# A change to a kernel

A Trainium2 kernel in raw Bass. Each change is traced through the code before it is run; then its result is given, and at the end why.

## The inputs

From the reference program:

~~~python
kernel_name = 'mk_seq_preln_d4_jaxref_r8_07a5ff'
~~~

The reference program's inputs, by name, type and shape:

~~~text
L0_attn_x: float32 [16, 256, 128]
L0_attn_Wqkv: float32 [384, 128]
L0_attn_Wproj: float32 [128, 128]
L0_attn_bproj: float32 [128]
L0_ffn_w_gate: int32 [384, 128]
L0_ffn_w_up: int32 [384, 128]
L0_ffn_w_down: int32 [128, 384]
L1_attn_Wqkv: float32 [128, 384]
L1_attn_bqkv: float32 [384]
L1_attn_Wout: float32 [128, 128]
L1_attn_bout: float32 [128]
L1_ffn_router_w: float32 [16, 128]
L1_ffn_correction_bias: float32 [16]
L1_ffn_gate_w: float32 [16, 128, 32]
L1_ffn_up_w: float32 [16, 128, 32]
L1_ffn_down_w: float32 [16, 32, 128]
L1_ffn_shared_gate_w: float32 [256, 128]
L1_ffn_shared_up_w: float32 [256, 128]
L1_ffn_shared_down_w: float32 [128, 256]
L2_attn_in_proj_w: float32 [128, 128]
L2_attn_conv_w: float32 [128, 1, 4]
L2_attn_conv_b: float32 [128]
L2_attn_W_q: float32 [128, 128]
L2_attn_W_k: float32 [128, 128]
L2_attn_W_v: float32 [128, 128]
L2_attn_W_alpha: float32 [128, 128]
L2_attn_b_alpha: float32 [128]
L2_attn_W_beta: float32 [128, 128]
L2_attn_b_beta: float32 [128]
L2_attn_out_proj_w: float32 [128, 128]
L2_ffn_W1: float32 [512, 128]
L2_ffn_b1: float32 [512]
L2_ffn_W2: float32 [128, 512]
L2_ffn_b2: float32 [128]
L3_attn_Wr: float32 [128, 2]
L3_attn_br: float32 [2]
L3_attn_step_bias: float32 [3]
L3_attn_ln1_g: float32 [128]
L3_attn_ln1_b: float32 [128]
L3_attn_ln2_g: float32 [128]
L3_attn_ln2_b: float32 [128]
L3_attn_ls1: float32 [128]
L3_attn_ls2: float32 [128]
L3_attn_Wqkv: float32 [128, 384]
L3_attn_Wout: float32 [128, 128]
L3_attn_Wgate: float32 [128, 128]
L3_attn_Win_ssm: float32 [128, 256]
L3_attn_conv_w: float32 [128, 1, 4]
L3_attn_conv_b: float32 [128]
L3_attn_Wout_ssm: float32 [128, 128]
L3_attn_Wg: float32 [128, 8]
L3_attn_W1: float32 [8, 128, 256]
L3_attn_W2: float32 [8, 256, 128]
L3_attn_W3: float32 [8, 128, 256]
L3_ffn_router_kernel_DE: float32 [128, 8]
L3_ffn_kernel_gating_EDF: float32 [8, 128, 256]
L3_ffn_kernel_up_EDF: float32 [8, 128, 256]
L3_ffn_kernel_down_EFD: float32 [8, 256, 128]
~~~

## The kernel

This version passes the check below. Parts that the changes do not touch are left out, as marked.

~~~python
from contextlib import ExitStack
import numpy as np
import concourse.bass as bass
from concourse import mybir
F32 = mybir.dt.float32
F32R = mybir.dt.float32r
BF16 = mybir.dt.bfloat16
I32 = mybir.dt.int32
ALU = mybir.AluOpType
ACT = mybir.ActivationFunctionType
AX = mybir.AxisListType
P = 128
BATCH, T, C = 16, 256, 128
TILES = BATCH * T // P
BLK = 512
NBLK = BATCH * T // BLK
# ... lines 17 to 37 left out
class Signal:
    def __init__(self, sem, per, base):
        self.sem, self.per, self.base = sem, per, base
    def at(self, it, k=None):
        return self.base + it * self.per + (self.per if k is None else k)
def begun(it):
    return not isinstance(it, int) or it > 0
def over(eng, n, body):
    body(0)
    with eng.Fori(1, n) as it:
        body(it)
def over_late(eng, n, body, late):
    body(0, lambda: None)
    with eng.Fori(1, n) as it:
        body(it, lambda: late(it - 1))
    late(n - 1)
class Kernel:
    def __init__(self, nc, ctx, dram):
# ... lines 56 to 59 left out
        self.ps = ctx.enter_context(nc.psum_tensor("ps", [P, 8, 512], F32))
        self.X = self.sb("X", [P, TILES, C])
        self.XT = self.sb("XT", [P, TILES * P])
# ... lines 63 to 65 left out
        self.scr2 = self.sb("scr2", [P, 9728])
# ... lines 67 to 70 left out
        at = 4096
        for name in ("l0", "l1a", "l1f"):
# ... lines 73 to 77 left out
        self.alloc_pack("l3m", self.scr2[:, 0:width["l3m"]])
# ... lines 79 to 81 left out
        self.stats = self.sb("stats", [P, 4, 6])
# ... lines 83 to 89 left out
        self.arrive = {n: self.sem("arrive_" + n) for n in
                       ("x", "const", "mask", "l0", "wint", "l1a", "l1f", "l2a", "l2f", "l3a", "l3m", "l3f")}
        self.stored = self.sem("stored")
        self.phase_end = self.sem("phase_end")
    def sb(self, name, shape, dt=F32):
        return self.ctx.enter_context(self.nc.sbuf_tensor(name, shape, dt))
    def sem(self, name):
        self.nsem += 1
        return self.ctx.enter_context(self.nc.semaphore(name))
    def signals(self, blocks, **per):
        found = {}
        for name, n in per.items():
            if name not in self.events:
                self.events[name] = [self.sem(name), 1 if name in PRIMED else 0]
            sem, base = self.events[name]
            found[name] = Signal(sem, n, base)
            self.events[name][1] = base + n * blocks
        return found
    def alloc_pack(self, name, ap):
        at, views = 0, {}
# ... lines 110 to 114 left out
    def carve(self, *shapes, base=None):
        out, at = [], 0
        base = self.scr if base is None else base
        for s in shapes:
            n = int(np.prod(s))
            v = base[:, at:at + n]
# ... lines 121 to 128 left out
        assert at <= base.shape[1], (at, base.shape)
        return out
    def step(self, pool):
        pool.tensor_tensor(self.neghalf[:, 62:63], self.neghalf[:, 60:61], self.neghalf[:, 61:62], ALU.add)
        pool.drain()
    def add_phase(self, **engines):
        self.phases.append(engines)
    def run(self, eng, name):
        for n, ph in enumerate(self.phases):
            if name in ph:
                ph[name](eng)
            if n < len(self.phases) - 1:
                eng.drain().then_inc(self.phase_end, 1)
                eng.wait_ge(self.phase_end, 5 * (n + 1))
def bc(ap, shape):
    return ap.broadcast_to(shape)
class Norm:
    def __init__(self, k, tiles, bank, router=None, tail_t=None, scale=None, shift=None, src=None):
        self.k, self.J, self.bank, self.router, self.tail_t = k, tiles, bank, router, tail_t
        self.scale, self.shift, self.src = scale, shift, src
        self.e = k.signals(TILES // tiles, var_ready=1, rstd_ready=1, xn_ready=1, turned=1, xt_ready=1,
                           **(dict(kept=1, logits_ready=1, logits_read=1) if router is not None else {}))
    def rows(self, it, j):
        return self.k.X[:, it * self.J + j, :] if self.src is None else self.src(it * self.J + j)
    def stats(self, dve, it):
        k, nc = self.k, self.k.nc
        for j in range(self.J):
            dve.bn_stats(k.stats[:, j, :], self.rows(it, j))
        dve.drain()
        for j in range(self.J):
            dve.bn_aggr(k.mv[:, j, :], k.stats[:, j, :])
        dve.drain()
        if begun(it):
            dve.wait_ge(self.e["rstd_ready"].sem, self.e["rstd_ready"].at(it - 1))
        dve.tensor_scalar_add(k.vare[:, 0:self.J], k.mv[:, 0:self.J, 1], LN_EPS).then_inc(self.e["var_ready"].sem, 1)
    def normalise(self, dve, it):
        k = self.k
        dve.wait_ge(self.e["rstd_ready"].sem, self.e["rstd_ready"].at(it))
        if begun(it):
            dve.wait_ge(self.e["turned"].sem, self.e["turned"].at(it - 1))
        for j in range(self.J):
            ins = dve.tensor_scalar(k.xn[:, j, :], self.rows(it, j), k.mv[:, j, 0:1], k.rstd[:, j:j + 1],
                                    ALU.subtract, ALU.mult)
        ins.then_inc(self.e["xn_ready"].sem, 1)
    def dve(self, dve, it):
        self.stats(dve, it)
        self.normalise(dve, it)
    def pool_rstd(self, pool, it):
        k = self.k
        pool.wait_ge(self.e["var_ready"].sem, self.e["var_ready"].at(it))
        if begun(it):
# ... lines 180 to 182 left out
    def pool_keep(self, pool, it):
        k = self.k
        pool.wait_ge(self.e["xt_ready"].sem, self.e["xt_ready"].at(it))
        k.step(pool)
        pool.tensor_copy(k.XT[:, bass.ts(it, self.J * P)], self.tail_t).then_inc(self.e["kept"].sem, 1)
    def pool(self, pool, it):
        self.pool_rstd(pool, it)
        if self.router is not None:
            self.pool_keep(pool, it)
    def pe(self, pe, it):
        k = self.k
        pe.wait_ge(self.e["xn_ready"].sem, self.e["xn_ready"].at(it))
        if begun(it):
            pe.wait_ge(self.e["xt_ready"].sem, self.e["xt_ready"].at(it - 1))
        for j in range(self.J):
            ins = pe.transpose(k.ps[:, self.bank, j * P:(j + 1) * P], k.xn[:, j, :], k.w["const"]["ident"])
        ins.then_inc(self.e["turned"].sem, 1)
    def pe_route(self, pe, it):
        k = self.k
        pe.wait_ge(self.e["xt_ready"].sem, self.e["xt_ready"].at(it))
        if begun(it):
# ... lines 204 to 209 left out
    def act(self, act, it):
        k = self.k
        act.wait_ge(self.e["turned"].sem, self.e["turned"].at(it))
        src = k.ps[:, self.bank, 0:self.J * P]
        if self.router is not None:
            if begun(it):
                act.wait_ge(self.e["kept"].sem, self.e["kept"].at(it - 1))
            if begun(it):
                act.wait_ge(self.e["logits_ready"].sem, self.e["logits_ready"].at(it - 1))
            dst = self.tail_t
        else:
            dst = k.XT[:, bass.ts(it, self.J * P)]
        if self.scale is None:
            act.activation(dst, src, ACT.Copy).then_inc(self.e["xt_ready"].sem, 1)
        else:
            act.activation(dst, src, ACT.Identity, bias=self.shift, scale=self.scale).then_inc(self.e["xt_ready"].sem, 1)
    def act_route(self, act, it):
        k = self.k
        n = self.router.shape[1]
        act.wait_ge(self.e["logits_ready"].sem, self.e["logits_ready"].at(it))
        for j in range(self.J):
            ins = act.activation(k.logits[:, it * self.J + j, 0:n], k.ps[:, self.bank, j * n:(j + 1) * n], ACT.Copy)
        ins.then_inc(self.e["logits_read"].sem, 1)
def phase_setup(k):
    nc = k.nc
    ln = Norm(k, 4, 0)
    def sp(sp):
        for name in ("const", "l0"):
            sp.dma_start(k.wload[name], k.dram[name]).then_inc(k.arrive[name], 16)
        sp.dma_start(k.X[:, :, :], k.dram["x"]).then_inc(k.arrive["x"], 16)
        sp.dma_start(k.wint, k.dram["wint"]).then_inc(k.arrive["wint"], 16)
        sp.dma_start(k.mpack[:, :], k.dram["mask"]).then_inc(k.arrive["mask"], 16)
        for name in ("l1a", "l1f", "l2a", "l2f", "l3a"):
            sp.dma_start(k.wload[name], k.dram[name]).then_inc(k.arrive[name], 16)
    def pool(pool):
        for name in PRIMED:
            pool.sem_inc(k.events[name][0], 1)
        pool.memset(k.neghalf[:, :], -0.5)
        pool.drain()
        over(pool, NBLK, lambda it: ln.pool(pool, it))
        pool.wait_ge(k.arrive["wint"], 16)
        pool.tensor_copy(k.wl0f, k.wint)
        pool.drain()
        pool.tensor_scalar(k.wl0f, k.wl0f, 1.0 / 127.0, None, ALU.mult)
        pool.drain()
    def dve(dve):
        dve.wait_ge(k.arrive["x"], 16)
        over(dve, NBLK, lambda it: ln.dve(dve, it))
        dve.wait_ge(k.arrive["const"], 16)
    def act(act):
        over(act, NBLK, lambda it: ln.act(act, it))
    def pe(pe):
        pe.wait_ge(k.arrive["const"], 16)
        over(pe, NBLK, lambda it: ln.pe(pe, it))
# ... lines 264 to 388 stand in the diff
    nc, ps = k.nc, k.ps
    outs = chunks // per_y
    routed_sig = dict(spread=routed, spread_read=routed) if routed else {}
    gated = b1 is None
    e = k.signals(NBLK, gu_ready=chunks, h_ready=chunks, down_done=chunks, y_read=outs, rows_done=1,
                  **(dict(act_ready=chunks) if gated else {}), **routed_sig)
    sil, hT, acc, hu, tmp = k.carve((2, 512), (2, 512), (4, 128), (512,), (4, 128))
    gate, up, down = w
    read, normed, turned, routes = (1, 4, 6, 8) if outs > 1 else (-1, 1, 2, 4)
    def pe(pe):
        if pre:
            pre(pe)
        def gu(it, c):
            if c >= 2:
                pe.wait_ge(e["h_ready"].sem, e["h_ready"].at(it, c - 1))
            else:
                if begun(it):
                    pe.wait_ge(e["h_ready"].sem, e["h_ready"].at(it - 1, chunks - 1 + c))
            if c < routed:
                if c:
                    pe.wait_ge(e["spread_read"].sem, e["spread_read"].at(it, c))
                else:
                    if begun(it):
                        pe.wait_ge(e["spread_read"].sem, e["spread_read"].at(it - 1))
            x = k.XT[:, bass.ts(it, BLK)]
            s = 2 * (c % 2)
            ins = pe.matmul(ps[:, s, :], gate[:, c * P:(c + 1) * P], x, start=True, stop=True)
            if gated:
                ins = pe.matmul(ps[:, s + 1, :], up[:, c * P:(c + 1) * P], x, start=True, stop=True)
            ins.then_inc(e["gu_ready"].sem, 1)
            if c < routed:
                pe.matmul(ps[:, 6, :], k.w["const"]["sel16"][0:16, c * P:(c + 1) * P],
                          comb_t[0:16, bass.ts(it, BLK)], start=True, stop=True).then_inc(e["spread"].sem, 1)
        def dn(it, c):
            y = c // per_y
            pe.wait_ge(e["h_ready"].sem, e["h_ready"].at(it, c + 1))
            if c % per_y == 0:
                if y >= 2:
                    pe.wait_ge(e["y_read"].sem, e["y_read"].at(it, y - 1))
                else:
                    if begun(it):
                        pe.wait_ge(e["y_read"].sem, e["y_read"].at(it - 1, outs - 1 + y if outs > 1 else 1))
            for j in range(4):
                ins = pe.matmul(ps[:, 4 + y % 2, j * P:(j + 1) * P], hT[:, c % 2, j * P:(j + 1) * P],
                                down[:, c * P:(c + 1) * P], start=(c % per_y == 0 and j == 0),
                                stop=(c % per_y == per_y - 1), skip_group_check=True)
            ins.then_inc(e["down_done"].sem, 1)
        def body(it, late):
            gu(it, 0)
            gu(it, 1)
            dn(it, 0)
            for c in range(2, chunks):
                gu(it, c)
                dn(it, c - 1)
                if c == turned:
                    late(0)
                if c == routes:
                    late(1)
            dn(it, chunks - 1)
        def late(it, stage):
            if ln and stage == 0:
                ln.pe(pe, it)
            if ln and stage == 1 and ln.router is not None:
                ln.pe_route(pe, it)
        over_staged(pe, NBLK, body, late, 2)
    def act(act):
        def one(it, c):
            act.wait_ge(e["gu_ready"].sem, e["gu_ready"].at(it, c + 1))
            if gated:
                if c >= 2:
                    act.wait_ge(e["h_ready"].sem, e["h_ready"].at(it, c - 1))
                else:
                    if begun(it):
                        act.wait_ge(e["h_ready"].sem, e["h_ready"].at(it - 1, chunks - 1 + c))
                act.activation(sil[:, c % 2, :], ps[:, 2 * (c % 2), :], func).then_inc(e["act_ready"].sem, 1)
            else:
                if c >= 2:
                    act.wait_ge(e["down_done"].sem, e["down_done"].at(it, c - 1))
                else:
                    if begun(it):
                        act.wait_ge(e["down_done"].sem, e["down_done"].at(it - 1, chunks - 1 + c))
                act.activation(hT[:, c % 2, :], ps[:, 2 * (c % 2), :], func, bias=b1[:, c:c + 1]).then_inc(e["h_ready"].sem, 1)
        def body(it, late):
            one(it, 0)
            one(it, 1)
            for c in range(2, chunks):
                one(it, c)
                if c == turned:
                    late(0)
                if c == routes:
                    late(1)
        def late(it, stage):
            if ln and stage == 0:
                ln.act(act, it)
            if ln and stage == 1 and ln.router is not None:
                ln.act_route(act, it)
        over_staged(act, NBLK, body, late, 2)
    def dve(dve):
# ... lines 487 to 497 left out
        def body(it, late):
            if read < 0:
                late(0)
            for c in range(chunks):
                if gated:
# ... lines 503 to 505 left out
                    else:
                        if begun(it):
# ... lines 508 to 520 left out
                if c == read:
                    late(0)
                if c == read + 1:
# ... lines 524 to 526 left out
        def late(it, stage):
            if stage == 0:
# ... lines 529 to 532 left out
                finish(dve, it, acc, tmp, e)
                dve.drain().then_inc(e["rows_done"].sem, 1)
            if stage == 1 and ln:
                ln.stats(dve, it)
            if stage == 2 and ln:
                ln.normalise(dve, it)
        if consts:
            consts.dve(dve)
        over_staged(dve, NBLK, body, late, 3)
    def pool(pool):
        if ln:
            over(pool, NBLK, lambda it: ln.pool(pool, it))
        if consts:
            consts.pool(pool)
    k.add_phase(pe=pe, act=act, dve=dve, pool=pool,
                **({"sp": store(e)} if store else {"sp": consts.sp} if consts else {}))
def tiles4(ap):
    return ap.rearrange("p (j c) -> p j c", c=P)
def row4(ap, n=4):
    return ap.rearrange("p (a c) -> p a c", a=1).broadcast_to([P, n, ap.shape[1]])
def pick_first_max(dve, v, code, work, picked):
    top, eq = work
    n, m = v.shape[1], v.shape[2]
    dve.tensor_reduce(top[:, 0:n], v, AX.X, ALU.max)
    dve.drain()
    dve.tensor_tensor(eq, v, spread_last(top[:, 0:n], m), ALU.is_equal)
    dve.drain()
    dve.tensor_tensor(eq, eq, row4(code, n), ALU.mult)
    dve.drain()
    dve.tensor_reduce(top[:, n:2 * n], eq, AX.X, ALU.max)
    dve.drain()
    dve.tensor_tensor(picked, eq, spread_last(top[:, n:2 * n], m), ALU.is_equal)
    dve.drain()
    dve.tensor_scalar(eq, picked, -BIG, None, ALU.mult)
    dve.drain()
    dve.tensor_tensor(v, v, eq, ALU.add)
    dve.drain()
def spread_last(ap, m):
    return ap.rearrange("p (n a) -> p n a", a=1).broadcast_to([P, ap.shape[1], m])
def phase_route_groups(k, comb_t):
    nc, ps, cst, w = k.nc, k.ps, k.w["const"], k.w["l1f"]
    e = k.signals(1, bounded=1, score_exp=1, combined=1)
    t = k.signals(NBLK, staged=1, comb_turned=1, comb_kept=1)
    expn, score, sb, eq, picked, sel, top, gs, g1, g2, geq, stage = k.carve(
        (32, 16), (32, 16), (32, 16), (32, 16), (32, 16), (32, 16), (256,), (32, 4), (32, 4), (32, 4), (32, 4), (4, 16))
    def act(act):
        act.wait_ge(e["bounded"].sem, e["bounded"].at(0))
        act.activation(expn, expn, ACT.Exp, scale=-1.0).then_inc(e["score_exp"].sem, 1)
        def body(it):
            act.wait_ge(t["comb_turned"].sem, t["comb_turned"].at(it))
            act.activation(comb_t[0:16, bass.ts(it, BLK)], ps[0:16, 0, :], ACT.Copy).then_inc(t["comb_kept"].sem, 1)
        over(act, NBLK, body)
    def pe(pe):
        pe.wait_ge(e["combined"].sem, e["combined"].at(0))
        def body(it):
            pe.wait_ge(t["staged"].sem, t["staged"].at(it))
            if begun(it):
                pe.wait_ge(t["comb_kept"].sem, t["comb_kept"].at(it - 1))
            for j in range(4):
                ins = pe.transpose(ps[0:16, 0, j * P:(j + 1) * P], stage[:, j, :], cst["ident"])
            ins.then_inc(t["comb_turned"].sem, 1)
        over(pe, NBLK, body)
    def pool(pool):
        pool.wait_ge(e["combined"].sem, e["combined"].at(0))
        def body(it):
            if begun(it):
                pool.wait_ge(t["comb_turned"].sem, t["comb_turned"].at(it - 1))
            k.step(pool)
            pool.tensor_copy(stage, k.combine[:, bass.ts(it, 4), :]).then_inc(t["staged"].sem, 1)
        over(pool, NBLK, body)
    def dve(dve):
        dve.wait_ge(k.arrive["l1f"], 16)
# ... lines 605 to 608 left out
        dve.reciprocal(score, expn)
# ... lines 610 to 612 left out
        four = lambda ap: ap.rearrange("p n (g m) -> p (n g) m", m=4)
# ... lines 614 to 645 left out
def phase_route_two(k, renormalise):
    cst = k.w["const"]
    e = k.signals(1, shifted=1, prob_exp=1)
    v, p, eq, picked, sel, top, pair = k.carve((32, 8), (32, 8), (32, 8), (32, 8), (32, 8), (128,), (2, 32))
# ... lines 650 to 652 left out
    def act(act):
        act.wait_ge(e["shifted"].sem, e["shifted"].at(0))
        act.activation(v, v, ACT.Exp).then_inc(e["prob_exp"].sem, 1)
        if soft:
            act.wait_ge(s["gap_ready"].sem, s["gap_ready"].at(0))
            act.activation(pair[:, 0, :], pair[:, 0, :], ACT.Exp).then_inc(s["gap_exp"].sem, 1)
# ... lines 659 to 705 left out
def over_staged(eng, n, body, late, stages):
    body(0, lambda stage: None)
    with eng.Fori(1, n) as it:
        body(it, lambda stage: late(it - 1, stage))
    for stage in range(stages):
        late(n - 1, stage)
# ... lines 712 to 716 left out
        (2, 4, 256), (2, 4, 256), (2, 4, 256), (2, 256), (2, 2, 4, 32), (2, 2, 128), base=k.scr_r))
class AttentionConstants:
# ... lines 719 to 721 left out
    def sp(self, sp):
        k, w, e = self.k, self.w, self.e
        wo, bqk = attention_buffers(k)[3], attention_buffers(k)[6]
        sp.wait_ge(k.arrive[self.name], 16)
        if self.biased:
            for n, src in enumerate(("bq", "bk")):
                for r in range(4):
                    for g in range(4):
                        at = 64 * (g // 2) + 16 * r + g % 2
                        sp.dma_start(bqk[at:at + 15:2, n:n + 1], w[src][32 * g:32 * g + 8, r:r + 1]).then_inc(
# ... lines 732 to 735 left out
    def pool(self, pool):
# ... lines 737 to 739 left out
        pool.wait_ge(k.arrive[self.name], 16)
# ... lines 741 to 745 left out
        for n, src in enumerate(("wq", "wk")):
            four = w[src].rearrange("p (r h g s d) -> p h r d g s", r=4, h=2, g=2, s=4)
# ... lines 748 to 761 left out
    def dve(self, dve):
# ... lines 763 to 766 left out
        dve.wait_ge(k.arrive["const"], 16)
# ... lines 768 to 778 left out
        if self.biased:
            dve.wait_ge(k.arrive[self.name], 16)
# ... lines 781 to 785 left out
    for it in range(n):
        body(it, (lambda stage: late(it - 1, stage)) if it else (lambda stage: None))
    for stage in range(stages):
        late(n - 1, stage)
def phase_attention(k, name, w, biased, causal, finish, ln):
    nc, ps, cst = k.nc, k.ps, k.w["const"]
# ... lines 792 to 795 left out
    PT, on, oT, tmp = k.carve((2, 4, 512), (2, 128), (256,), (2, 128), base=k.scr)
# ... lines 797 to 820 left out
    def pool(pool):
        def combined(c, half):
# ... lines 823 to 830 left out
            four = n.rearrange("p q (a c) -> p q a c", a=1).broadcast_to([P, 2, 4, 8])
# ... lines 832 to 843 left out
    def pe(pe):
        pe.wait_ge(k.arrive["mask"], 16)
        pe.wait_ge(k.arrive["l1f"], 16)
# ... lines 847 to 914 left out
        def turn_values(c):
# ... lines 916 to 922 left out
            ins.then_inc(e["o_turned"].sem, 1)
# ... lines 924 to 928 left out
        def project(c):
# ... lines 930 to 935 left out
            if has(c - 4):
                pe.wait_ge(ln.e["xt_ready"].sem, ln.e["xt_ready"].at(c - 4))
# ... lines 938 to 941 left out
        def turn_maxima(c, half):
            pe.wait_ge(e["comb_ready"].sem, e["comb_ready"].at(c, half + 1))
            if half:
                if has(c + 2):
                    pe.wait_ge(e["qk_split"].sem, e["qk_split"].at(c + 2))
                if has(c - 2):
                    pe.wait_ge(ln.e["xt_ready"].sem, ln.e["xt_ready"].at(c - 2))
                pe.wait_ge(e["v_kept"].sem, e["v_kept"].at(c))
            else:
                if has(c - 2):
                    pe.wait_ge(e["proj_read"].sem, e["proj_read"].at(c - 2))
# ... lines 953 to 962 left out
        def project_out(c):
# ... lines 964 to 966 left out
            ins.then_inc(e["proj_ready"].sem, 1)
        def project_values(c):
# ... lines 969 to 971 left out
            ins.then_inc(e["v_ready"].sem, 1)
        def route(c):
            pe.wait_ge(ln.e["xt_ready"].sem, ln.e["xt_ready"].at(c))
# ... lines 975 to 1011 left out
    def act(act):
        def exponentials(b, s):
# ... lines 1014 to 1019 left out
            act.activation(PT[:, g % 2, 2 * x:2 * x + 2, :], ps[:, 4:6, :],
                           ACT.Exp).then_inc(e["prob_ready"].sem, 1)
# ... lines 1022 to 1029 left out
        def keep_maxima(c, half):
            act.wait_ge(e["mt_turned"].sem, e["mt_turned"].at(c, half + 1))
            if half == 0:
                act.wait_ge(e["v_ready"].sem, e["v_ready"].at(c))
# ... lines 1034 to 1037 left out
            act.activation(mt[:, half, :], ps[:, 7, 0:256], ACT.Copy).then_inc(e["mt_kept"].sem, 1)
        def keep_values(c):
            act.wait_ge(e["v_ready"].sem, e["v_ready"].at(c))
# ... lines 1041 to 1046 left out
        def keep_sums(c):
            act.wait_ge(e["pv_done"].sem, e["pv_done"].at(c))
            if has(c - 1):
                act.wait_ge(e["o_turned"].sem, e["o_turned"].at(c - 1))
            act.activation(ob, ps[:, 6, :], ACT.Copy).then_inc(e["o_kept"].sem, 1)
        def keep_heads(c):
            act.wait_ge(e["heads_turned"].sem, e["heads_turned"].at(c))
            if has(c - 1):
                act.wait_ge(e["proj_ready"].sem, e["proj_ready"].at(c - 1))
# ... lines 1056 to 1060 left out
        def keep_logits(c):
            act.wait_ge(ln.e["logits_ready"].sem, ln.e["logits_ready"].at(c))
            n = ln.router.shape[1]
            act.activation(k.logits[:, 2 * c:2 * c + 2, 0:n], ps[:, 7, 256:256 + 2 * n].rearrange("p (j n) -> p j n", n=n),
                           ACT.Copy).then_inc(ln.e["logits_read"].sem, 1)
# ... lines 1066 to 1085 left out
    def dve(dve):
        def maxima(c, p):
# ... lines 1088 to 1091 left out
            blocks = 4 if causal else 2
# ... lines 1093 to 1108 left out
        def normalised(c):
            dve.wait_ge(e["o_turned"].sem, e["o_turned"].at(c))
# ... lines 1111 to 1121 left out
        for b, s in steps:
# ... lines 1123 to 1128 left out
            if s == 5 and has(b - 1):
                dve.wait_ge(e["proj_ready"].sem, e["proj_ready"].at(b - 1))
# ... lines 1131 to 1143 left out
def phase_delta_inputs(k, qkv, alpha, beta):
    nc, ps, w = k.nc, k.ps, k.w["l2a"]
# ... lines 1146 to 1149 left out
    def pe(pe):
        pe.wait_ge(k.arrive["l2a"], 16)
        def body(it, late):
            if begun(it):
                pe.wait_ge(e["conv_ready"].sem, e["conv_ready"].at(it - 1))
            pe.matmul(ps[:, 0, :], w["win"], k.XT[:, bass.ts(it, BLK)], start=True,
                      stop=True).then_inc(e["xp_ready"].sem, 1)
            late()
# ... lines 1158 to 1167 left out
    def act(act):
        def body(it, late):
            act.wait_ge(e["conv_ready"].sem, e["conv_ready"].at(it))
            act.activation(sg, c, ACT.Sigmoid).then_inc(e["conv_gate"].sem, 1)
            late()
        def late(it):
            act.wait_ge(e["five_ready"].sem, e["five_ready"].at(it))
            act.activation(sq, ps[:, 1:5, 0:256], ACT.Square).then_inc(e["squares"].sem, 1)
            act.wait_ge(e["gates_ready"].sem, e["gates_ready"].at(it))
            act.activation(gz, gz, ACT.Sigmoid).then_inc(e["gates_kept"].sem, 1)
        over_late(act, NBLK, body, late)
    def pool(pool):
        pool.memset(rn[:, :, 4:6], 1.0)
        pool.drain()
        def body(it):
            pool.wait_ge(e["norms_ready"].sem, e["norms_ready"].at(it))
            pool.tensor_tensor(rn[:, :, 0:4], n2, k.neghalf[:, 0:16].rearrange("p (a b) -> p a b", b=4), ALU.pow).then_inc(e["inverse_norms"].sem, 1)
        over(pool, NBLK, body)
    def dve(dve):
        dve.wait_ge(k.arrive["l2a"], 16)
        def body(it, late):
            dve.wait_ge(e["xp_ready"].sem, e["xp_ready"].at(it))
            conv_taps(dve, two(c), two(ps[:, 0, :]), w["cw"], w["cb"])
            dve.drain().then_inc(e["conv_ready"].sem, 1)
            late()
            dve.wait_ge(e["conv_gate"].sem, e["conv_gate"].at(it))
            dve.tensor_tensor(xc, c, sg, ALU.mult).then_inc(e["xc_ready"].sem, 1)
            dve.drain()
        def late(it):
# ... lines 1197 to 1199 left out
            dve.tensor_tensor(gz[:, 0], ps[:, 1:5, 384:512], row4(w["ba"]), ALU.add).then_inc(e["gates_ready"].sem, 1)
# ... lines 1201 to 1221 left out
def phase_decays(k, alpha, la, gam):
    ps, cst = k.ps, k.w["const"]
# ... lines 1224 to 1226 left out
    def act(act):
        act.wait_ge(e["clamped"].sem, e["clamped"].at(0))
        act.activation(la, alpha, ACT.Ln).then_inc(e["logs"].sem, 1)
        act.wait_ge(e["log_sums"].sem, e["log_sums"].at(0))
        act.activation(gam, ps[:, 0, 0:128].rearrange("p (a b) -> p a b", a=2), ACT.Exp)
    def pe(pe):
        pe.wait_ge(e["logs"].sem, e["logs"].at(0))
        flat = la.rearrange("p t h -> p (t h)")
        pe.matmul(ps[:, 0, 0:64], cst["upinc"], flat, start=True, stop=True)
        pe.matmul(ps[:, 0, 64:128], cst["gt"], flat, start=True, stop=True).then_inc(e["log_sums"].sem, 1)
    k.add_phase(dve=dve, act=act, pe=pe)
def phase_delta_rule(k, qkv, beta, la, gam):
    nc, ps, cst, w = k.nc, k.ps, k.w["const"], k.w["l2a"]
# ... lines 1240 to 1245 left out
    ln = Norm(k, 4, 7)
    slu, ratio, fade, kqo = k.carve((8, 128), (8, 128), (8, 128), (2, 2, 384))
    tri, Y0, XY, T1, XTm, levels, first, eye, U, S, R, oT, wkt, dim = k.carve(
        (2, 8, 256), (8, 64), (2, 2, 4, 64), (8, 64), (8, 128), (5, 64), (64,), (64,), (4, 128), (2, 128), (2, 128),
        (512,), (2, 128), (2, 128), base=k.scr2)
# ... lines 1251 to 1261 left out
    def tl(it):
        return slice(4 * it, 4 * it + 4)
# ... lines 1264 to 1271 left out
    def there(it):
        return 0 <= it < NBLK
    def wait(eng, name, it, n=None):
        if there(it):
            eng.wait_ge(e[name].sem, e[name].at(it, n))
    def pool(pool):
# ... lines 1278 to 1280 left out
        def window(it):
# ... lines 1282 to 1299 left out
            if there(a):
                wait(pool, "ratio_sum", a - 1)
                logs = la[:, tl(a), :].rearrange("p t h -> p (t h)")
                pool.tensor_tensor(slu, row4(cst["upinc"], 8), spread_last(logs, P), ALU.mult).then_inc(e["sums_ready"].sem, 1)
# ... lines 1304 to 1306 left out
        for it in range(-2, NBLK + 2):
            window(it)
    def pe(pe):
        pe.transpose(ps[:, 7, 0:P], cst["lvl"][:, 0:P], cst["ident"]).then_inc(masks[1], 1)
# ... lines 1311 to 1339 left out
        def small(out, left, right, start, pos, stop=False):
# ... lines 1341 to 1416 left out
        def state(v):
            wait(pe, "u0_kept", v)
            wait(pe, "wkt_ready", v)
            if there(v - 2):
                pe.wait_ge(ln.e["xt_ready"].sem, ln.e["xt_ready"].at(v - 2))
# ... lines 1422 to 1447 left out
        def project(v):
            wait(pe, "oT_kept", v)
            for t in range(4):
                ins = pe.matmul(ps[:, 6, t * P:(t + 1) * P], oT[:, t * P:(t + 1) * P], w["wout"], start=True, stop=True)
            ins.then_inc(e["out_ready"].sem, 1)
# ... lines 1453 to 1496 left out
        for it in range(-1, NBLK + 2):
            window(it)
    def act(act):
        def four(bank, n, rows):
            return ps[rows, bank, 256 * n:256 * n + 256].rearrange("p (n c) -> p n c", c=64)
# ... lines 1502 to 1513 left out
        def keep_corner(it, hf):
            wait(act, "corner_ready", it, hf + 1)
            act.activation(XTm[parts[0], units(hf), 64:128], four(2 * hf, 0, parts[0]),
                           ACT.Copy).then_inc(e["corner_kept"].sem, 1)
        def ratios(a, c):
            wait(act, "ratio_sum", a, c + 1)
            wait(act, "tri_kept", a - 1)
            act.activation(ratio[:, units(c)].rearrange("p u c -> p (u c)"), ps[:, 4 + c, :],
                           ACT.Exp).then_inc(e["ratio_exp"].sem, 1)
        def keep_qk(a, t):
# ... lines 1524 to 1529 left out
            act.activation(turned(a, t), ps[:, 4 + t % 2, 0:n], ACT.Copy).then_inc(e["qk_kept"].sem, 1)
        def keep_values(v, c):
            name = "u%d_" % c
            wait(act, name + "ready", v)
            if c == 0:
                wait(act, "o_ready", v - 1)
            act.activation(chunk(U, c), tiles4(ps[:, 6 + c, 0:256]), ACT.Copy).then_inc(e[name + "kept"].sem, 1)
        def keep_outputs(v):
            wait(act, "o_ready", v)
            wait(act, "out_ready", v - 1)
            act.activation(oT, ps[:, 6, :], ACT.Copy).then_inc(e["oT_kept"].sem, 1)
# ... lines 1541 to 1573 left out
        for it in range(-1, NBLK + 3):
            window(it)
    def dve(dve):
# ... lines 1577 to 1580 left out
            dve.tensor_copy(eye[parts[a], :], cst["ident"][parts[a], c])
# ... lines 1582 to 1611 left out
        def seeds(a):
# ... lines 1613 to 1618 left out
            dve.tensor_tensor(Y0, Y0, row4(eye, 8), ALU.add).then_inc(e["seed_ready"].sem, 1)
        def keep_state(v):
            wait(dve, "s_ready", v)
            wait(dve, "carry_ready", v - 1)
            dve.tensor_tensor(S, tiles4(ps[:, 7, 0:256]), row4(cst["bd64"], 2), ALU.mult).then_inc(e["s_kept"].sem, 1)
        def carried(v):
# ... lines 1625 to 1628 left out
            dve.tensor_tensor(R, chunk(qkv[:, tl(v), 256:384], 1), R, ALU.add).then_inc(e["rhs_ready"].sem, 1)
        def subtract_rows(v):
            wait(dve, "out_ready", v)
            xb = k.X[:, tl(v), :]
# ... lines 1633 to 1662 left out
        for it in range(-1, NBLK + 2):
            window(it)
    k.add_phase(pe=pe, act=act, dve=dve, pool=pool)
def phase_ternary(k, names):
    ps, cst, w = k.ps, k.w["const"], k.w["l2f"]
    e = k.signals(len(names), abs_rows=1, abs_sum=1)
    ones, part, s, t = k.carve((128,), (2,), (4,), (512,))
    magic = 1.5 * 2.0 ** 23
    def pe(pe):
        for n in range(len(names)):
            pe.wait_ge(e["abs_rows"].sem, e["abs_rows"].at(n))
            pe.matmul(ps[:, 0, 2 * n:2 * n + 1], ones, part[:, n:n + 1], start=True, stop=True).then_inc(e["abs_sum"].sem, 1)
    def dve(dve):
        dve.wait_ge(k.arrive["l2f"], 16)
# ... lines 1677 to 1697 left out
def phase_mix_inputs(k, xp, ssm, gate, wsum, rest):
    nc, ps, w, cst = k.nc, k.ps, k.w["l3a"], k.w["const"]
    e = k.signals(NBLK, xs_ready=1, xz_ready=1, nat_in=1, z_gate=1, g_gate=1, r_biased=1, r_kept=1,
                  conv_ready=1, conv_gate=1, ssm_in=1, ssm_out=1, ssm_read=1, gg_used=1)
    xs, c, sg, zg, u, gg, r, al, hl, tm = k.carve(
        (512,), (512,), (512,), (512,), (512,), (4, 128), (4, 4), (4, 1), (3, 4), (4, 4))
    def pool(pool):
        def body(it):
            if begun(it):
                pool.wait_ge(e["nat_in"].sem, e["nat_in"].at(it - 1))
            k.step(pool)
            pool.tensor_copy(xs, k.XT[:, bass.ts(it, BLK)]).then_inc(e["xs_ready"].sem, 1)
        over(pool, NBLK, body)
    def pe(pe):
        def body(it, late):
# ... lines 1713 to 1718 left out
            pe.wait_ge(e["xs_ready"].sem, e["xs_ready"].at(it))
# ... lines 1720 to 1724 left out
        def late(it):
            pe.wait_ge(e["ssm_in"].sem, e["ssm_in"].at(it))
            for j in range(4):
                ins = pe.matmul(ps[:, 4, j * P:(j + 1) * P], u[:, j * P:(j + 1) * P], w["wssm"], start=True, stop=True)
            ins.then_inc(e["ssm_out"].sem, 1)
        over_late(pe, NBLK, body, late)
    def act(act):
        def body(it):
# ... lines 1733 to 1737 left out
            act.activation(gg, tiles4(ps[:, 2, :]), ACT.Sigmoid).then_inc(e["g_gate"].sem, 1)
# ... lines 1739 to 1779 left out
        def late(it):
            dve.wait_ge(e["ssm_out"].sem, e["ssm_out"].at(it))
            for j in range(4):
                ins = dve.tensor_scalar(ssm[:, it * 4 + j, :], ps[:, 4, j * P:(j + 1) * P],
                                        rest[:, bass.ds(it * 4 + j, 1)], None, ALU.mult)
            ins.then_inc(e["ssm_read"].sem, 1)
        over_late(dve, NBLK, body, late)
    k.add_phase(pe=pe, act=act, pool=pool, dve=dve)
def eight_layers(nc, dram):
    with ExitStack() as ctx:
        k = Kernel(nc, ctx, dram)
        region = lambda at, n: k.region[:, at:at + n * TILES].rearrange("p (t c) -> p t c", t=TILES)
        X = k.X
        phase_setup(k)
        phase_linear_attention(k)
        def add_y(bias=None):
            def finish(dve, it, acc, tmp, e):
                y = tiles4(k.ps[:, 4, :])
                xb = X[:, bass.ts(it, 4), :]
# ... lines 1799 to 1809 left out
        def add_attention(dve, it, y, tmp, e):
            dve.tensor_tensor(tmp, y, row4(k.w["l1a"]["bout"], 2), ALU.add).then_inc(e["proj_read"].sem, 1)
            dve.drain()
            xb = X[:, bass.ts(it, 2), :]
# ... lines 1814 to 1832 left out
        def load_experts(sp):
            sp.dma_start(k.wload["l3m"], dram["l3m"]).then_inc(k.arrive["l3m"], 16)
# ... lines 1835 to 1839 left out
        def blend(dve, it, y, tmp, e):
            tl = bass.ts(it, 2)
            dve.tensor_tensor(tmp, y, gate[:, tl, :], ALU.mult).then_inc(e["proj_read"].sem, 1)
# ... lines 1843 to 1849 left out
        phase_attention(k, "l3a", w, False, False, blend,
                        Norm(k, 2, 7, router=w["wg"], tail_t=tail_t, scale=w["g2"], shift=w["be2"],
                             src=lambda t: xp[:, t, :]))
# ... lines 1853 to 1864 left out
        def experts_here(pe):
            pe.wait_ge(k.arrive["l3m"], 16)
            pe.wait_ge(k.arrive["l3f"], 16)
        def late_load(sp):
            sp.dma_start(k.wload["l3f"], dram["l3f"]).then_inc(k.arrive["l3f"], 16)
# ... lines 1870 to 1874 left out
        def last(dve, it, acc, tmp, e):
            xb = X[:, bass.ts(it, 4), :]
            dve.tensor_tensor(xb, xb, acc, ALU.add)
            dve.drain()
        def store(e):
            def sp(sp):
                def body(it):
                    sp.wait_ge(e["rows_done"].sem, e["rows_done"].at(it))
                    sp.dma_start(dram["out"][:, bass.ts(it, 4), :], X[:, bass.ts(it, 4), :]).then_inc(k.stored, 16)
# ... lines 1884 to 1903 left out
def phase_twice_normed(k, xp, consts):
    first = k.signals(NBLK, var1_ready=1, rstd1_ready=1)
    w = k.w["l3a"]
    ln = Norm(k, 4, 7, scale=w["g1"], shift=w["be1"], src=lambda t: xp[:, t, :])
    def dve(dve):
        def body(it):
# ... lines 1910 to 1923 left out
            xb = k.X[:, bass.ts(it, 4), :]
# ... lines 1925 to 1928 left out
    def pool(pool):
        def body(it):
            pool.wait_ge(first["var1_ready"].sem, first["var1_ready"].at(it))
            if begun(it):
                pool.wait_ge(ln.e["xn_ready"].sem, ln.e["xn_ready"].at(it - 1))
            pool.tensor_tensor(k.rstd[:, :], k.vare[:, :], k.neghalf[:, 0:4], ALU.pow).then_inc(first["rstd1_ready"].sem, 1)
            ln.pool(pool, it)
        over(pool, NBLK, body)
        consts.pool(pool)
    def act(act):
        act.wait_ge(k.arrive["l3a"], 16)
        over(act, NBLK, lambda it: ln.act(act, it))
    def pe(pe):
        over(pe, NBLK, lambda it: ln.pe(pe, it))
# ... lines 1943 to 1974 left out
def layout(x):
# ... lines 1976 to 1998 left out
    w["l3a"] = dict(wr=g(n + "Wr"), br=rows(g(n + "br")), sb=rows(g(n + "step_bias")),
# ... lines 2000 to 2002 left out
                    wq=heads_four(qkv[:, 0:128]), wk=heads_four(qkv[:, 128:256]), wv=qkv[:, 256:384],
# ... lines 2004 to 2029 left out
~~~

## The check

Each version is built for the chip and then run in the instruction-level simulator with its race detector on. The run must end, and the outputs must be finite and agree with the reference within bounds. A version can fail by a data race, a semaphore race, a deadlock, NaN or inf, wrong values, a read of memory that it has not written, or a refusal by the build. The simulator fills memory that was never written with NaN and refuses most reads of bytes that still belong to an earlier tile. The race detector takes semaphore waits and drains, with what follows from them, as order. Queue order serves between TensorE's matmuls and transposes, except in the row-tile case below; on another engine it does not order a compute instruction's write after an earlier compute instruction's read, whatever the distance. It also counts as data races, when nothing orders them, two engines on one PSUM bank and 32-partition quadrant, reads included; two matmuls from different row tiles of one tiling mode into one bank and quadrant; and two Pool instructions in which different Q7 cores both read or both write the same 16 partitions, the cores being counted from each operand's start partition. A wait on an engine's compute instruction covers its earlier compute instructions. Most reads of SBUF or PSUM bytes last written under another tensor's name are refused, padding included.

## Change 1, to the kernel above

~~~diff
--- before.py
+++ after.py
@@ -264,125 +264,158 @@
     k.add_phase(sp=sp, pool=pool, dve=dve, act=act, pe=pe)
 def phase_linear_attention(k):
     nc, ps, w, cst = k.nc, k.ps, k.w["l0"], k.w["const"]
-    e = k.signals(NBLK, xs_ready=1, q_ready=1, kv_ready=1, neg_ready=2, exp_ready=2, phi_ready=1, v_ready=1,
-                  prod_ready=1, bd_ready=1, out_ready=1, norm_ready=1, proj_ready=1, proj_read=1)
-    ln = Norm(k, 4, 7)
-    xs, qneg, kneg, phq, phk, vb, bd, ksb, rden, oT, tmp = k.carve(
-        (512,), (512,), (4, 128), (512,), (4, 128), (4, 129), (2, 128), (2, 128), (512,), (512,), (4, 128),
-        base=k.scr2)
-    def kpart(lo):
-        return ps[:, 1:3, :].rearrange("p b (t c) -> p b t c", c=256)[:, :, :, lo:lo + 128]
-    def four(ap):
-        return ap.rearrange("p (b t) c -> p b t c", b=2)
+    e = k.signals(NBLK, bias_added=1, q_ready=1, kv_ready=1, q_read=1, k_read=1, v_ready=1, phq_ready=1, phk_ready=1,
+                  prod_ready=1, bd_ready=1, out_ready=1, norm_ready=1, o_turned=1, oT_kept=1, proj_ready=1, proj_read=1)
+    ln = Norm(k, 4, 6)
+    eq, rq, ek, rk, phq, phk, vb, bd, den, o, oT = k.carve(
+        (512,), (512,), (512,), (512,), (2, 512), (4, 128), (4, 129), (2, 144), (4, 16), (4, 128), (512,), base=k.scr2)
+    ones_set = k.sem("ones_set")
+    heads16 = cst["bd8"].rearrange("p (h d) -> p h d", d=8)[:, :, 0]
+    def tl(it):
+        return slice(4 * it, 4 * it + 4)
+    def cols(it):
+        return slice(BLK * it, BLK * it + BLK)
+    def there(it):
+        return 0 <= it < NBLK
+    def wait(eng, name, it):
+        if there(it):
+            eng.wait_ge(e[name].sem, e[name].at(it))
     def pool(pool):
-        pool.memset(vb[:, :, 128:129], 1.0)
-        def body(it, late):
-            if begun(it):
-                pool.wait_ge(e["kv_ready"].sem, e["kv_ready"].at(it - 1))
-            k.step(pool)
-            pool.tensor_copy(xs, k.XT[:, bass.ts(it, BLK)]).then_inc(e["xs_ready"].sem, 1)
-            late()
-        over_late(pool, NBLK, body, lambda it: ln.pool(pool, it))
+        pool.memset(vb[:, :, 128:129], 1.0).then_inc(ones_set, 1)
+        pool.wait_ge(k.arrive["l0"], 16)
+        for it in range(NBLK):
+            pool.tensor_tensor(k.X[:, tl(it), :], k.X[:, tl(it), :], row4(w["bproj"]), ALU.add).then_inc(
+                e["bias_added"].sem, 1)
+        for it in range(NBLK):
+            ln.pool(pool, it)
     def pe(pe):
         pe.wait_ge(k.arrive["l0"], 16)
-        def body(it, late):
-            if begun(it):
-                pe.wait_ge(e["phi_ready"].sem, e["phi_ready"].at(it - 1))
-            pe.matmul(ps[:, 0, :], w["wq"], k.XT[:, bass.ts(it, BLK)], start=True, stop=True).then_inc(e["q_ready"].sem, 1)
-            pe.wait_ge(e["xs_ready"].sem, e["xs_ready"].at(it))
-            for j in range(4):
-                ins = pe.matmul(ps[:, 1 + j // 2, (j % 2) * 256:(j % 2) * 256 + 256], xs[:, j * P:(j + 1) * P],
-                                w["wkv"], start=True, stop=True)
-            ins.then_inc(e["kv_ready"].sem, 1)
-            late(0)
-            pe.wait_ge(e["phi_ready"].sem, e["phi_ready"].at(it))
-            pe.wait_ge(e["v_ready"].sem, e["v_ready"].at(it))
-            for b in range(2):
+        pe.wait_ge(ones_set, 1)
+        def sums(b):
+            wait(pe, "phk_ready", b)
+            wait(pe, "v_ready", b)
+            wait(pe, "bd_ready", b - 1)
+            for s in range(2):
                 for j in range(2):
-                    ins = pe.matmul(ps[:, 3, b * 256:b * 256 + 129], phk[:, 2 * b + j, :], vb[:, 2 * b + j, :],
+                    ins = pe.matmul(ps[:, 3, s * 256:s * 256 + 129], phk[:, 2 * s + j, :], vb[:, 2 * s + j, :],
                                     start=(j == 0), stop=(j == 1))
             ins.then_inc(e["prod_ready"].sem, 1)
-            late(1)
-            late(2)
-        def late(it, stage):
-            if stage == 0:
-                pe.wait_ge(e["bd_ready"].sem, e["bd_ready"].at(it))
-                for b in range(2):
-                    pe.matmul(ps[:, 4, b * 256:(b + 1) * 256], bd[:, b, :], phq[:, b * 256:(b + 1) * 256],
-                              start=True, stop=True)
-                    ins = pe.matmul(ps[:, 5, b * 256:(b + 1) * 256], ksb[:, b, :], phq[:, b * 256:(b + 1) * 256],
-                                    start=True, stop=True)
-                ins.then_inc(e["out_ready"].sem, 1)
-            if stage == 1:
-                pe.wait_ge(e["norm_ready"].sem, e["norm_ready"].at(it))
-                if begun(it):
-                    pe.wait_ge(e["proj_read"].sem, e["proj_read"].at(it - 1))
-                for j in range(4):
-                    ins = pe.matmul(ps[:, 6, j * P:(j + 1) * P], oT[:, j * P:(j + 1) * P], w["wproj"], start=True, stop=True)
-                ins.then_inc(e["proj_ready"].sem, 1)
-            if stage == 2:
-                ln.pe(pe, it)
-        over_staged(pe, NBLK, body, late, 3)
+        def queries(a):
+            wait(pe, "q_read", a - 1)
+            pe.matmul(ps[:, 0, :], w["wq"], k.XT[:, cols(a)], start=True, stop=True).then_inc(e["q_ready"].sem, 1)
+        def keys_values(a):
+            wait(pe, "v_ready", a - 1)
+            for j in range(4):
+                ins = pe.matmul(ps[:, 1 + j // 2, (j % 2) * 256:(j % 2) * 256 + 256],
+                                k.XT[:, BLK * a + j * P:BLK * a + j * P + P], w["wkv"], start=True, stop=True)
+            ins.then_inc(e["kv_ready"].sem, 1)
+        def uses(b):
+            wait(pe, "bd_ready", b)
+            wait(pe, "phq_ready", b)
+            wait(pe, "norm_ready", b - 1)
+            for j in range(4):
+                ins = pe.matmul(ps[:, 4 + j // 2, (j % 2) * 256:(j % 2) * 256 + 144], phq[:, b % 2, j * P:(j + 1) * P],
+                                bd[:, j // 2, :], start=True, stop=True)
+            ins.then_inc(e["out_ready"].sem, 1)
+        def turn(c):
+            wait(pe, "norm_ready", c)
+            if there(c - 2):
+                pe.wait_ge(ln.e["xt_ready"].sem, ln.e["xt_ready"].at(c - 2))
+            for j in range(4):
+                ins = pe.transpose(ps[:, 6, j * P:(j + 1) * P], o[:, j, :], cst["ident"])
+            ins.then_inc(e["o_turned"].sem, 1)
+        def project(c):
+            wait(pe, "oT_kept", c)
+            wait(pe, "proj_read", c - 1)
+            for j in range(4):
+                ins = pe.matmul(ps[:, 7, j * P:(j + 1) * P], oT[:, j * P:(j + 1) * P], w["wproj"], start=True, stop=True)
+            ins.then_inc(e["proj_ready"].sem, 1)
+        for it in range(NBLK + 3):
+            if there(it - 1):
+                sums(it - 1)
+            if there(it):
+                queries(it)
+            if there(it - 2):
+                turn(it - 2)
+            if there(it):
+                keys_values(it)
+            if there(it - 1):
+                uses(it - 1)
+            if there(it - 2):
+                project(it - 2)
+            if there(it - 3):
+                ln.pe(pe, it - 3)
     def act(act):
-        def body(it, late):
-            for n, t in enumerate((qneg, kneg)):
-                act.wait_ge(e["neg_ready"].sem, e["neg_ready"].at(it, n + 1))
-                act.activation(t, t, ACT.Exp).then_inc(e["exp_ready"].sem, 1)
-            act.wait_ge(e["kv_ready"].sem, e["kv_ready"].at(it))
-            act.wait_ge(e["phi_ready"].sem, e["phi_ready"].at(it))
-            if begun(it):
-                act.wait_ge(e["prod_ready"].sem, e["prod_ready"].at(it - 1))
-            act.activation(vb[:, :, 0:128].rearrange("p (b t) c -> p b t c", b=2), kpart(128),
-                           ACT.Copy).then_inc(e["v_ready"].sem, 1)
-            late()
-        over_late(act, NBLK, body, lambda it: ln.act(act, it))
+        def feature(a, exp, pos, src, ready, read, after):
+            wait(act, ready, a)
+            wait(act, after, a - 1)
+            act.activation(exp, src, ACT.Exp)
+            act.activation(pos, src, ACT.Relu).then_inc(e[read].sem, 1)
+        def kpart(lo):
+            return ps[:, 1:3, :].rearrange("p b (t c) -> p b t c", c=256)[:, :, :, lo:lo + 128]
+        for it in range(NBLK + 3):
+            if there(it):
+                feature(it, eq, rq, ps[:, 0, :], "q_ready", "q_read", "phq_ready")
+            if there(it - 2):
+                wait(act, "o_turned", it - 2)
+                wait(act, "proj_ready", it - 3)
+                act.activation(oT, ps[:, 6, :], ACT.Copy).then_inc(e["oT_kept"].sem, 1)
+            if there(it):
+                four = lambda ap: ap.rearrange("p (b t c) -> p b t c", b=2, t=2)
+                feature(it, four(ek), four(rk), kpart(0), "kv_ready", "k_read", "phk_ready")
+                wait(act, "prod_ready", it - 1)
+                act.activation(vb[:, :, 0:128].rearrange("p (b t) c -> p b t c", b=2), kpart(128),
+                               ACT.Copy).then_inc(e["v_ready"].sem, 1)
+            if there(it - 3):
+                ln.act(act, it - 3)
     def dve(dve):
         dve.wait_ge(k.arrive["l0"], 16)
-        def body(it, late):
-            dve.wait_ge(e["q_ready"].sem, e["q_ready"].at(it))
-            dve.tensor_scalar_min(qneg, ps[:, 0, :], 0.0).then_inc(e["neg_ready"].sem, 1)
-            dve.wait_ge(e["kv_ready"].sem, e["kv_ready"].at(it))
-            dve.tensor_scalar_min(four(kneg), kpart(0), 0.0).then_inc(e["neg_ready"].sem, 1)
-            late(0)
-            dve.wait_ge(e["exp_ready"].sem, e["exp_ready"].at(it, 1))
-            if begun(it):
-                dve.wait_ge(e["out_ready"].sem, e["out_ready"].at(it - 1))
-            dve.scalar_tensor_tensor(phq, ps[:, 0, :], 0.0, qneg, ALU.max, ALU.add)
-            dve.wait_ge(e["exp_ready"].sem, e["exp_ready"].at(it, 2))
-            for b in range(2):
-                ins = dve.scalar_tensor_tensor(phk[:, 2 * b:2 * b + 2, :], kpart(0)[:, b], 0.0,
-                                               kneg[:, 2 * b:2 * b + 2, :], ALU.max, ALU.add)
-            ins.then_inc(e["phi_ready"].sem, 1)
-            late(1)
-            dve.wait_ge(e["prod_ready"].sem, e["prod_ready"].at(it))
-            for b in range(2):
-                dve.tensor_tensor(bd[:, b, :], ps[:, 3, b * 256:b * 256 + 128], cst["bd8"], ALU.mult)
-                ins = dve.tensor_scalar(ksb[:, b, :], cst["bd8"], ps[:, 3, b * 256 + 128:b * 256 + 129], None, ALU.mult)
-            ins.then_inc(e["bd_ready"].sem, 1)
-            late(2)
-        def late(it, stage):
-            if stage == 0:
-                dve.wait_ge(e["out_ready"].sem, e["out_ready"].at(it))
-                dve.tensor_scalar_add(rden, ps[:, 5, :], 1e-6)
-                dve.drain()
-                dve.reciprocal(rden, rden)
-                dve.drain()
-                if begun(it):
-                    dve.wait_ge(e["proj_ready"].sem, e["proj_ready"].at(it - 1))
-                dve.tensor_tensor(oT, ps[:, 4, :], rden, ALU.mult).then_inc(e["norm_ready"].sem, 1)
-            if stage == 1:
-                dve.wait_ge(e["proj_ready"].sem, e["proj_ready"].at(it))
-                dve.tensor_tensor(tmp, ps[:, 6, :].rearrange("p (j c) -> p j c", c=P),
-                                  w["bproj"].rearrange("p (a c) -> p a c", a=1).broadcast_to([P, 4, P]),
-                                  ALU.add).then_inc(e["proj_read"].sem, 1)
-                dve.drain()
-                xb = k.X[:, bass.ts(it, 4), :]
-                dve.tensor_tensor(xb, xb, tmp, ALU.add)
-                dve.drain()
-                ln.stats(dve, it)
-            if stage == 2:
-                ln.normalise(dve, it)
-        over_staged(dve, NBLK, body, late, 3)
+        def features(a):
+            wait(dve, "q_read", a)
+            wait(dve, "out_ready", a - 2)
+            dve.scalar_tensor_tensor(phq[:, a % 2], eq, 1.0, rq, ALU.min, ALU.add).then_inc(e["phq_ready"].sem, 1)
+            wait(dve, "k_read", a)
+            wait(dve, "prod_ready", a - 1)
+            dve.scalar_tensor_tensor(phk.rearrange("p t c -> p (t c)"), ek, 1.0, rk, ALU.min,
+                                     ALU.add).then_inc(e["phk_ready"].sem, 1)
+        def blocks(b):
+            wait(dve, "prod_ready", b)
+            wait(dve, "out_ready", b - 1)
+            both = ps[:, 3, :].rearrange("p (s c) -> p s c", s=2)
+            dve.tensor_tensor(bd[:, :, 0:128], both[:, :, 0:128], row4(cst["bd8"], 2), ALU.mult)
+            sums = both[:, :, 128:129].broadcast_to([P, 2, 16])
+            mask = heads16.rearrange("p (a h) -> p a h", a=1).broadcast_to([P, 2, 16])
+            dve.tensor_tensor(bd[:, :, 128:144], sums, mask, ALU.mult).then_inc(e["bd_ready"].sem, 1)
+        def divide(c):
+            wait(dve, "out_ready", c)
+            out = ps[:, 4:6, :].rearrange("p b c -> p (b c)").rearrange("p (j c) -> p j c", c=256)
+            dve.tensor_scalar_add(den, out[:, :, 128:144], 1e-6)
+            dve.drain()
+            dve.reciprocal(den, den)
+            dve.drain()
+            wait(dve, "o_turned", c - 1)
+            part = den.rearrange("p j (h a) -> p j h a", a=1).broadcast_to([P, 4, 16, 8])
+            dve.tensor_tensor(o.rearrange("p j (h d) -> p j h d", d=8),
+                              out[:, :, 0:128].rearrange("p j (h d) -> p j h d", d=8), part,
+                              ALU.mult).then_inc(e["norm_ready"].sem, 1)
+        def add_rows(c):
+            wait(dve, "proj_ready", c)
+            wait(dve, "bias_added", c)
+            xb = k.X[:, tl(c), :]
+            dve.tensor_tensor(xb, xb, tiles4(ps[:, 7, :]), ALU.add)
+            dve.drain().then_inc(e["proj_read"].sem, 1)
+        for it in range(NBLK + 3):
+            if there(it - 2):
+                divide(it - 2)
+            if there(it - 1):
+                blocks(it - 1)
+            if there(it - 3):
+                ln.normalise(dve, it - 3)
+            if there(it):
+                features(it)
+            if there(it - 2):
+                add_rows(it - 2)
+                ln.stats(dve, it - 2)
     k.add_phase(pool=pool, pe=pe, act=act, dve=dve)
 def phase_ffn(k, w, chunks, per_y, func=ACT.Silu, b1=None, comb_t=None, routed=0, comb=None, finish=None, ln=None,
               pre=None, store=None, consts=None):
~~~

### Trace

1. The diff in order.
 - Signals: `xs_ready`, `neg_ready`, `exp_ready` and `phi_ready` go. `bias_added`, `q_read`, `k_read`, `phq_ready`, `phk_ready`, `o_turned` and `oT_kept` come, all per block 1, plus the one-off `ones_set`.
 - `Norm` moves to bank 6, and `scr2` is carved anew.
 - Pool: ones column, eight bias adds into X, then `ln.pool`.
 - PE: banks 0 (q), 1-2 (kv), 3 (sums), 4-5 (outputs), 6 (o transposed, and the norm), 7 (projection), unrolled over `it` = 0..10.
 - ACT: Exp and Relu from banks 0 and 1-2, v copy, oT copy, norm copy.
 - DVE: phq/phk, bd of 144 columns, division with 16 denominators per token, add into X.

2. Space and names. The carve is 4·512 + 1024 + 512 + 516 + 288 + 64 + 512 + 512 = 5476 of 9728 columns. `l3m` also lies in `scr2`, under the same tensor and loaded much later. The lines that place `l0` are left out; no overlap is shown. `PRIMED` is left out too.

3. Does the algebra hold? The product `phk.T @ vb` gives [k, v], with the key sum in column 128. `bd[:, :, 0:128]` masks it by `bd8`. `bd[:, :, 128:144]` is the key sum times `heads16`, column 8h of `bd8`, so partition p is 1 where p//8 = h. `phq` as lhsT gives [token, 144]: numerators and one denominator per head. `divide` broadcasts each over 8 columns, as `bd8` does with `d=8`. A 256-row sequence is two tiles, matching `bd[:, j // 2, :]`. The o transposes restore [channel, token] for `wproj`. The feature becomes min(exp x, 1) + relu x, equal to exp(min(x,0)) + max(x,0). The bias enters X earlier. Values agree up to rounding.

4. Shapes and engines. Bank 3 is split as two 256-column halves and bd is [P,2,144]. In `blocks` and in the division only one input is PSUM, which the Trainium skill's PSUM page requires of VectorE. The division has [P,4,16,8] operands, three free dims; the DVE page on scalar operands gives the tensor-tensor form three 3-D patterns, partitions being dim 0 apart. Matmul outputs are 512, 256, 129, 144 or 128 columns, within a bank; 256+144 = 400 fits. Pool touches only SBUF.

5. Bank 0: `queries(a)` waits `q_read(a-1)`, raised by the Relu after the Exp, both ACT reads. Banks 1-2: `keys_values(a)` waits `v_ready(a-1)`, on ACT's last read, which covers the k reads. Bank 3: `sums(b)` waits `bd_ready(b-1)`, the later of DVE's two reads. Banks 4-5: `uses(b)` waits `norm_ready(b-1)`, after the denominator read. Bank 7: `project(c)` waits `proj_read(c-1)`, on the drain behind DVE's add. All closed.

6. Bank 6 has two users. At `it` = 5, PE runs `turn(3)`, `project(3)`, `ln.pe(2)`. Can `turn(3)` overwrite norm block 1 while ACT reads it? `ln.pe(1)` was issued at `it` = 4, and `turn(3)` waits `xt_ready` of block 1. Can `ln.pe(2)` overwrite o of block 3? `project(3)` before it waits `oT_kept(3)`, ACT's read. At `it` = 2 there is no earlier norm and `there(-2)` is false. At `it` = 10 only `ln.pe(7)` runs, after `project(7)` at 9. Closed.

7. SBUF reuse.
 - eq/rq: ACT waits `phq_ready(a-1)`; ek/rk wait `phk_ready(a-1)`.
 - phq has two slots, and DVE waits `out_ready(a-2)`. phk waits `prod_ready(a-1)`.
 - vb: ACT waits `prod_ready(it-1)`; the ones column reaches PE through `pe.wait_ge(ones_set, 1)`.
 - bd waits `out_ready(b-1)`, o waits `o_turned(c-1)`, oT waits `proj_ready(it-3)`.
 - den: `divide(c+1)` writes it after `divide(c)`'s read on the same DVE queue. Queue order is not enough, but `add_rows(c)` drains in between. Inside `divide`, drains stand after the add and after the reciprocal.

8. XT is now read directly by keys and values as stationary operand, and `ln.act(it-3)` overwrites its block. It waits `turned(it-3)`, from a PE instruction issued after `queries(it-3)` and `keys_values(it-3)`, so those reads are covered. The removed xs copy leaves no reader.

9. X: Pool adds the bias per block after `pool.wait_ge(k.arrive["l0"], 16)`; DVE's `add_rows(c)` waits `bias_added(c)` before touching that block. `dve.drain()` comes before `ln.stats` reads the rows. Pool's eight adds touch disjoint blocks.

10. Norm scratch under the new order: `stats(c)` runs at `it` = c+2, `normalise(c)` at c+3 before `stats(c+1)`. So mv holds block c when read. Overwriting mv by `bn_aggr` comes after `add_rows`' drain and the drain in `stats`. vare waits `rstd_ready(it-1)`. xn waits `turned(it-1)`. The printed `pool_rstd` waits `var_ready`; its remaining lines are left out and unchanged.

11. Deadlock, middle trip `it` = 4.
 - PE `sums(3)` needs DVE's `features(3)`, ACT's v copy 3 and `blocks(2)`, all of trip 3. `queries(4)` needs `q_read(3)`.
 - `turn(2)` needs DVE `divide(2)`, which needs `uses(2)` and `turn(1)` from PE trip 3, and DVE past `add_rows(1)`, which needs `project(1)` of PE trip 3.
 - `uses(3)` needs `blocks(3)`, which needs `sums(3)`, already issued.
 - `project(2)` needs ACT's oT copy, reached after `q_ready(4)`.
 - `ln.pe(1)` needs `normalise(1)`, reached after `blocks(3)`, with var of block 1 from trip 3.
 - DVE `features(4)` needs ACT's q and k of trip 4, whose PE matmuls precede. `add_rows(2)` needs `project(2)`.
 No edge points forward. First trips skip by `there`; the tail (8, 9, 10) drops heads of the chain only.

12. Semaphore totals: each name gets eight increments per phase, one per block, matching `k.signals(NBLK, ...=1)`. Names shared with later phases, such as `o_turned` and `v_ready`, carry on from the advanced base, behind the phase barrier. `ones_set` has one increment.

13. Weighing: no fault was found. The riskiest new access is bank 6, shared by o's transposes and the norm; `pe.wait_ge(ln.e["xt_ready"].sem, ln.e["xt_ready"].at(c - 2))` and the `oT_kept` wait in `project` close it. What remains is the unseen carve and `PRIMED` lines. The forecast is a pass.

Verdict before the run: it passes the check (chance of passing: 84 in 100).

### Result

The version passed the check. It also gave the right result on a Trainium2 chip.

## Why change 1 passed

A near version failed with a data race:

~~~text
RaceCondition: Single-core race (core 0)
READ(scr2) without proper synchronization with prior op WRITE(scr2) which is Pool instruction #18, but this READ is only synchronized with Pool instructions through #17.
Prior Instruction I-20564 :  PL Memset wait:S[phase_end]>=5 out=[dt.float32@scr2_set+3712:[[9728, 128], [129, 4]]] mode=Const constant=1065353216 
Current Instruction I-819 :  PE Matmult wait:S[v_ready]>=1 out=[dt.float32@ps_set+1536:[[4096, 128], [1, 129]]] in=[dt.float32@scr2_set+3584:[[9728, 128], [1, 129]], dt.float32@scr2_set+3072:[[9728, 128], [1, 128]]] start_tensor_calc=True stop_tensor_calc=False tile_size=(128, 128) tile_position=(0, 0) 
~~~

From that version to this one:

~~~diff
--- before.py
+++ after.py
@@ -270,4 +270,5 @@
     eq, rq, ek, rk, phq, phk, vb, bd, den, o, oT = k.carve(
         (512,), (512,), (512,), (512,), (2, 512), (4, 128), (4, 129), (2, 144), (4, 16), (4, 128), (512,), base=k.scr2)
+    ones_set = k.sem("ones_set")
     heads16 = cst["bd8"].rearrange("p (h d) -> p h d", d=8)[:, :, 0]
     def tl(it):
@@ -281,5 +282,5 @@
             eng.wait_ge(e[name].sem, e[name].at(it))
     def pool(pool):
-        pool.memset(vb[:, :, 128:129], 1.0)
+        pool.memset(vb[:, :, 128:129], 1.0).then_inc(ones_set, 1)
         pool.wait_ge(k.arrive["l0"], 16)
         for it in range(NBLK):
@@ -290,4 +291,5 @@
     def pe(pe):
         pe.wait_ge(k.arrive["l0"], 16)
+        pe.wait_ge(ones_set, 1)
         def sums(b):
             wait(pe, "phk_ready", b)
~~~

The place most easily broken is the ones column of `vb`. Pool writes it once with `pool.memset(vb[:, :, 128:129], 1.0)`, and PE reads it in `sums` as the last of the 129 columns of `vb[:, 2 * s + j, :]`. The waits in `sums` are on `phk_ready` (DVE), `v_ready` (ACT) and, from the second block, `bd_ready` (DVE). ACT writes only `vb[:, :, 0:128]`, and in the first block none of these covers Pool's write. The old code had such a cover: PE waited for `xs_ready`, raised by a later Pool instruction, and the change removed that copy.

The near version's message shows this: the PE Matmult I-819, waiting on `v_ready`, reads 129 columns from scr2 offset 3584; the Pool Memset I-20564 wrote from 3712, which is 3584 + 128; and PE was synchronized with Pool only through instruction #17, the memset being #18. The versions differ only in the `ones_set` semaphore, its increment on the memset and `pe.wait_ge(ones_set, 1)`. The rule, from the check's statement and the message, is that a read of what another engine wrote needs a wait that covers the writer; the Trainium skill's overview likewise says that engines synchronize only through semaphores.

The trace in hindsight. The forecast was right. Step 7 decided it: "the ones column reaches PE through `pe.wait_ge(ones_set, 1)`", though without noting that the removed `xs_ready` wait had given that order before.

Step 11 is right where it says `sums(3)` needs "`blocks(2)`, all of trip 3". `sums(3)` does wait for `bd_ready` of block 2, and DVE runs `blocks(it - 1)`, so the fact holds at `it` = 3. 

Step 2 rested on left-out lines for `l0` and `PRIMED`, and step 10 for part of `pool_rstd`. The pass settles these for the simulator, and the right result on the chip agrees.

To carry over. When a change removes a copy whose semaphore also ordered an earlier one-off write by the same engine, such as a constant column set by a memset, check that every reader of that write on another engine still waits on something that covers it.
